# A change to a kernel

A Trainium2 kernel in raw Bass. Each change is traced through the code before it is run; then its result is given, and at the end why.

## The inputs

From the reference program:

~~~python
kernel_name = 'mk_seq_postln_d2_jaxref_r8_99eb1a'
~~~

The reference program's inputs, by name, type and shape:

~~~text
L0_attn_x: float32 [2, 1024, 128]
L0_attn_Wq: float32 [512, 128]
L0_attn_Wk: float32 [512, 128]
L0_attn_Wv: float32 [1024, 128]
L0_attn_Wg: float32 [1024, 128]
L0_attn_Wo: float32 [128, 1024]
L0_attn_gn_weight: float32 [1024]
L0_attn_gn_bias: float32 [1024]
L0_ffn_norm1_w: float32 [128]
L0_ffn_norm2_w: float32 [128]
L0_ffn_Wq: float32 [128, 128]
L0_ffn_Wdkv: float32 [64, 128]
L0_ffn_Wuk: float32 [128, 64]
L0_ffn_Wuv: float32 [128, 64]
L0_ffn_Wo: float32 [128, 128]
L0_ffn_ln_g: float32 [64]
L0_ffn_ln_b: float32 [64]
L0_ffn_gate_w: float32 [4, 128]
L0_ffn_gate_b: float32 [4]
L0_ffn_W1: float32 [4, 512, 128]
L0_ffn_b1: float32 [4, 512]
L0_ffn_W2: float32 [4, 128, 512]
L0_ffn_b2: float32 [4, 128]
L1_attn_Wq: float32 [128, 128]
L1_attn_bq: float32 [128]
L1_attn_Wk: float32 [128, 128]
L1_attn_bk: float32 [128]
L1_attn_Wv: float32 [128, 128]
L1_attn_bv: float32 [128]
L1_attn_Wo: float32 [128, 128]
L1_ffn_weight: float32 [128, 128]
~~~

## The kernel

This version passes the check below. Parts that the changes do not touch are left out, as marked.

~~~python
from contextlib import ExitStack
from itertools import accumulate
import concourse.bass as bass
from concourse import mybir
import numpy as np
F32 = mybir.dt.float32
BF16 = mybir.dt.bfloat16
I32 = mybir.dt.int32
U32 = mybir.dt.uint32
ALU = mybir.AluOpType
ACT = mybir.ActivationFunctionType
AX = mybir.AxisListType
P = 128
B, T = 2, 1024
NT = T // P
NTILE = B * NT
RH, RD, RV = 8, 64, 128
AH, AD = 16, 8
HG = 4
NG = AH // HG
NS = 3
VW = 32
KV = 64
# ... lines 24 to 26 left out
HALF = 64
Q_OF, K_OF = (0, 0, 0, 1, 1, 1, 2), (0, 1, 2, 0, 1, 2, 0)
NPROD = len(Q_OF)
SROWS = NPROD * AD
# ... lines 31 to 35 left out
QSCALE = AD ** -0.5
C = 512
QT = C // P
MAXIMA = HG * QT
O_LAG, N_LAG, Y_LAG = 2, 4, 6
SORTED = NT + NE - 1
# ... lines 42 to 83 left out
        step = HALF * k + lane[:, None] + 1
# ... lines 85 to 145 left out
        self.tensor, self.words, self.at, self.most = tensor, words, 0, 0
    def tile(self, *shape, dtype=F32, rows=P):
        n = int(np.prod(shape))
        words = n if dtype != BF16 else (n + 1) // 2
        a = self.tensor[0:rows, self.at:self.at + words]
        self.at += words
        self.most = max(self.most, self.at)
        assert self.at <= self.words, (self.at, self.words)
        if dtype != F32:
            a = a.bitcast(dtype)
        if len(shape) == 1:
            return a
        names = " ".join("abcde"[:len(shape)])
        sizes = {k: s for k, s in zip("abcde", shape)}
        return a.rearrange(f"p ({names}) -> p {names}", **sizes)
def build(nc, d, out, phases=5):
    ctx = ExitStack()
    with ctx:
        words = 52000
        A = Arena(ctx.enter_context(nc.sbuf_tensor("arena", [P, words], F32)), words)
        PS = ctx.enter_context(nc.psum_tensor("banks", [P, 8, 512], F32))
        def sem(name):
            return ctx.enter_context(nc.semaphore(name))
        def bank(b):
            return PS[:, b, :]
# ... lines 171 to 175 left out
        ys_dram = [nc.dram_tensor(f"expert_rows_{b}", [T + SORTED * P, P], F32, kind="Internal").ap() for b in range(B)]
        X = A.tile(NTILE, P)
        ident = A.tile(P)
# ... lines 179 to 181 left out
        mv = A.tile(NTILE, 2)
        newt = A.tile(2, 16)
        rstd = A.tile(16)
        epst = A.tile(2)
        sq = A.tile(P)
        xss, xrr, shift = A.tile(NTILE), A.tile(NTILE), A.tile(NTILE)
# ... lines 188 to 213 left out
        A.at = common_end
# ... lines 215 to 222 left out
        V = A.tile(B, NT, AH, VW)
# ... lines 224 to 231 left out
        kq = [[A.tile(C) for _ in range(2)] for _ in range(2)]
# ... lines 233 to 235 left out
        lat = osb[:, 0, :].rearrange("p (t e) -> p t e", e=KV)
        latT = [On[0:KV, 4 * c:4 * c + 4, :].rearrange("p t e -> p (t e)") for c in range(2)]
        lvar, lrs, ltmp = A.tile(NT), A.tile(NT), A.tile(NT)
        at = A.at
        A.at = turned_at
        hn_, hT = [A.tile(4, P) for _ in range(2)], [A.tile(C) for _ in range(2)]
# ... lines 242 to 247 stand in the diff
        norms, lnp = A.tile(2), A.tile(2, rows=KV)
        lst, lmv = A.tile(NT, 6), A.tile(NT, 2)
        latent_end = A.at
        wout = A.tile(P)
        table_at = A.at
# ... lines 253 to 258 stand in the diff
        h2T = A.tile(T)
# ... lines 260 to 265 stand in the diff
        assert A.at <= latent_end
        A.at = pick_at
        b1, gateb, steps = A.tile(NE * EM), A.tile(NE), A.tile(NT + SORTED + 1)
# ... lines 269 to 280 left out
        dve_step, pool_step, act_step = sem("dve_step"), sem("pool_step"), sem("act_step")
# ... lines 282 to 299 left out
        load2, x_ready, x_squared = sem("load_latent"), sem("x_ready"), sem("x_squared")
        counts = {}
        def chain(eng, s):
            def link(ins):
                counts[s.name] = counts.get(s.name, 0) + 1
                ins.then_inc(s, 1)
                eng.wait_ge(s, counts[s.name])
            return link
# ... lines 308 to 310 left out
        def rsqrt(eng, link, y, v, tmp):
            link(eng.tensor_scalar(y.bitcast(I32), v.bitcast(I32), -0.5, RSQRT_SEED, ALU.mult, ALU.add))
            for k in range(3):
                link(eng.scalar_tensor_tensor(out=tmp, in0=y, scalar=-0.5, in1=y, op0=ALU.mult, op1=ALU.mult))
                link(eng.tensor_tensor(tmp, tmp, v, ALU.mult))
                ins = eng.scalar_tensor_tensor(out=y, in0=tmp, scalar=1.5, in1=y, op0=ALU.add, op1=ALU.mult)
                if k < 2:
                    link(ins)
            return ins
        def root_of(eng, link, y, v, tmp):
            link(eng.tensor_tensor(y, v, epst[:, 1:2].to_broadcast(list(v.shape)), ALU.pow))
            link(eng.tensor_tensor(tmp, y, y, ALU.mult))
            link(eng.tensor_tensor(tmp, tmp, v, ALU.mult))
            link(eng.tensor_scalar(tmp, tmp, -0.5, 1.5, ALU.mult, ALU.add))
            return eng.tensor_tensor(y, y, tmp, ALU.mult)
# ... lines 326 to 336 left out
        def layer_norm(dve, link, eps, lo=0, hi=NTILE):
            v_ = nc.vector
            link(v_.tensor_scalar(rstd[:, lo:hi], mv[:, lo:hi, 1], eps, None, ALU.add))
            link(rsqrt(v_, link, newt[:, 1, lo:hi], rstd[:, lo:hi], newt[:, 0, lo:hi]))
            for i in range(lo, hi):
                ins = v_.tensor_scalar(X[:, i, :], X[:, i, :], mv[:, i, 0:1], newt[:, 1, i:i + 1],
                                       ALU.subtract, ALU.mult)
            return ins
        def squares_of_x(act, link, b):
            act.wait_ge(x_ready, b + 1)
            for i in range(b * NT, (b + 1) * NT):
                ins = nc.scalar.activation(sq, X[:, i, :], ACT.Square, accum_out=xss[:, i:i + 1])
                if i % NT < NT - 1:
                    link(ins)
                else:
                    ins.then_inc(x_squared, 1)
                    act.wait_ge(x_squared, b + 1)
# ... lines 354 to 596 left out
        def _(act):
# ... lines 598 to 604 left out
            for n in range(NTILE + 2):
# ... lines 606 to 630 left out
                if 0 <= i < NTILE:
                    act.wait_ge(g_done, i + 1)
                    ready(act, u_ready, i)
                    s_.activation(sig.rearrange("p s t -> p (s t)"), pair(0), ACT.Silu).then_inc(g_silu, 1)
                if n == NT + 3:
                    squares_of_x(act, link, 0)
            barrier(act, 1)
        load_gate, load_picks = sem("load_gate"), sem("load_picks")
# ... lines 639 to 644 stand in the diff
        KINDS = ("normed", "turned", "turned_copied", "q_made", "lat_made", "lat_normed", "lat_turned",
                 "lat_copied", "k_made", "v_made", "v_kept", "q_rot_done", "q_full", "q_part0", "q_rem",
                 "q_part1", "q_part2", "k_rot_done", "k_full", "k_part0", "k_rem", "k_part1", "k_part2")
        pj = {k: sem("p_" + k) for k in KINDS}
        part_stored = [[sem(f"{w}_parts_stored_{c}") for c in range(2)] for w in "qk"]
        PART_DMAS = (3, 3)
# ... lines 651 to 655 left out
        ring_full, ring_dve, ring_act = sem("ring_full"), sem("ring_used_by_dve"), sem("ring_used_by_act")
# ... lines 657 to 664 left out
        BLOCKS = 2 * B * NG
# ... lines 666 to 669 left out
        LOAD_AT = {7: (0, 3), 10: (1, 4), 11: (9, 12)}
        LEADS = (12, 12)
# ... lines 672 to 677 left out
        NU = len(us)
# ... lines 679 to 691 left out
        def experts_of(b):
            z = first_unit(2 * NG * (b + 1)) + 1 + Y_LAG
            one, two = 2 * b, 2 * b + 1
            pace, tile, end = ((4, 12, 17), (2, 15, 24))[b]
            at = [(-7, ("square", (b, 0))), (-6, ("square", (b, 1))), (0, ("square", (b, 2))), (1, ("square", (b, 3))),
# ... lines 697 to 699 left out
            for i in range(SORTED + 1):
                step = tile + min(i, SORTED - 1) // pace
                at += [(step, ("h", (b, i)))] * (i < SORTED) + [(step, ("y", (b, i - 1)))] * (i > 0)
                at += [(step + 1, ("put", (b, i - 1)))] * (i > 0)
# ... lines 704 to 712 stand in the diff
                scans.setdefault(scanned(u), []).append(u)
            for m in range(MS):
                end = first_unit(m + 1)
                after.setdefault(scanned(end - 1) + 1, []).extend([("M", m), ("split", m)])
                after.setdefault(end + 1 + O_LAG, []).append(("O", m))
                if m // 2 % NG == NG - 1:
# ... lines 719 to 724 stand in the diff
            for step, e in ((-10, ("L", 0)), (-10, ("L", 1)), (-9, ("W", 0)), (-8, ("T", 0)), (-7, ("T", 1)),
                            (-6, ("P", 0)), (-5, ("P", 1)), (-4, ("R", 0)), (-3, ("R", 1)),
                            (0, ("L", 2)), (2, ("Ta", 2)), (3, ("P", 2)), (4, ("R", 2))):
# ... lines 728 to 734 stand in the diff
                        seq.append(("S", (s, x)))
                    seq += pairs[x * len(pairs) // 2:(x + 1) * len(pairs) // 2]
                    if 0 < s <= NU:
# ... lines 738 to 745 stand in the diff
        by_act = list(accumulate(int(e[0] in BY_ACT or e[0] in BY_BOTH) for e in ring))
        def emptied(eng, r):
            if ring[r][0] not in BY_ACT:
                eng.wait_ge(ring_dve, by_dve[r])
            if ring[r][0] in BY_ACT or ring[r][0] in BY_BOTH:
                eng.wait_ge(ring_act, by_act[r])
# ... lines 752 to 758 stand in the diff
            return slice(i * P, (i + 1) * P)
        def attention():
            def ring_bank(r):
                return RING[r % len(RING)]
            @block.sync
            def _(sp):
                def store_parts(l, b):
                    for c in range(2):
                        cols = slice(c * C, (c + 1) * C)
# ... lines 768 to 821 left out
                def fetch_rows(b):
                    sp.wait_ge(ys_put[b], 16 * SORTED)
                    sp.wait_ge(x_summed, 2 * b)
                    rows = ys_dram[b][0:T].rearrange("(t p) o -> p t o", p=P)
# ... lines 826 to 839 left out
                store_parts(0, 0)
                for n in range(NG):
# ... lines 842 to 848 stand in the diff
                load_picks_of(0)
                for t, name in ((wqkv, "a_wqkv"), (bqk, "a_bqk")):
                    sp.dma_start(t, d[name]).then_inc(load4, 16)
                sp.dma_start(bv, d["a_bv"].to_broadcast([P, P])).then_inc(load4, 16)
# ... lines 853 to 858 stand in the diff
                load_all(8)
                load_all(9)
# ... lines 861 to 871 left out
                sp.dma_start(tw, d["t_w"]).then_inc(load5, 16)
            @block.gpsimd
# ... lines 874 to 883 stand in the diff
                        ready(pool, mrow[k % 2], PARTS * 16 * (k // 2))
                        link(g_.tensor_copy(part[0], nm1))
                        link(g_.tensor_tensor(nm2, nm1, part[0], ALU.subtract))
                        link(g_.tensor_copy(part[1], nm2))
                        g_.tensor_tensor(part[2], nm2, part[1], ALU.subtract).then_inc(m_split, 1)
# ... lines 889 to 891 left out
                        for i in range(PARTS):
                            rows = Qs[n % NS][SROWS + i:SROWS + i + HALF + 1:HALF, c].rearrange("r x (j q) -> r (x j) q", q=P)
# ... lines 894 to 899 stand in the diff
                        g_.tensor_tensor(hn[:, :, 0:P], U[:, t, :], spread(xrr[:, t], NT, P), ALU.mult) \
                          .then_inc(e_normed, 1)
                    elif kind == "sort":
                        pool.wait_ge(e_placed, k + 1)
                        pool.wait_ge(xs_cleared, 16 * B)
                        for t in range(NT):
                            g_.indirect_dma_start(xs_dram[k], bass.IndirectOffsetOnAxis(slot_i[:, t:t + 1], 0),
                                                  hn[:, t, :], None).then_inc(e_sorted[k], 16)
# ... lines 908 to 924 left out
                    elif kind == "root":
                        t = slice(k * NT, (k + 1) * NT)
                        pool.wait_ge(x_statted, 2 * (k + 1))
# ... lines 928 to 943 stand in the diff
                        parted(pool, "k_part1", k)
                        g_.tensor_tensor(parts[1][k % 2][:, 2, :], rem[1][k % 2], parts[1][k % 2][:, 1, :],
                                         ALU.subtract).then_inc(pj["k_part2"], 1)
                pool.wait_ge(load5, 16)
                g_.memset(ones, 1.0).then_inc(t_ones, 1)
# ... lines 949 to 955 stand in the diff
                for kind, k in order():
                    if kind in RINGED:
                        r = place[kind, k]
                        bk = bank(ring_bank(r))
                        if r >= len(RING):
                            emptied(pe, r - len(RING))
                    if kind == "A":
# ... lines 963 to 976 left out
                        first = ring_bank(r)
                        qc, qo = qt // QT, qt % QT * P
                        for par in range(2):
                            rows = slice(HALF * par, HALF * par + SROWS)
# ... lines 981 to 984 left out
                        for z, (one, two) in enumerate(terms):
                            for par in range(2):
# ... lines 987 to 992 stand in the diff
                        nc.tensor.transpose(bk[0:MAXIMA, 0:P], mx[k % 2][:, 0, :], ident).then_inc(ring_full, 1)
                    elif kind == "S":
# ... lines 995 to 1014 left out
                        for z in range(2 * diag):
                            for par in range(2):
                                rows = slice(HALF * par, HALF * (par + 1))
# ... lines 1018 to 1021 left out
                    elif kind == "V":
                        u, x = k
                        m, kt = us[u]
                        n, c = divmod(m, 2)
                        b, g = divmod(n % (B * NG), NG)
                        if x == 0:
# ... lines 1028 to 1033 stand in the diff
                        o = max(lo - c * C, x * C // 2)
                        end = (x + 1) * C // 2
                        for h in range(HG if o < end else 0):
# ... lines 1037 to 1123 left out
                        nc.tensor.matmul(bk, wqkv[:, "qk".index(kind), :], hT1[k % 2], start=True, stop=True) \
# ... lines 1125 to 1149 left out
            def _(act):
                link = chain(act, act_step)
                s_ = nc.scalar
                for kind, k in order():
# ... lines 1154 to 1168 left out
                    elif kind == "V":
                        u, x = k
                        m, kt = us[u]
                        if x == 1 and kt == tiles(m) - 1:
                            act.wait_ge(av_done, u + 1)
                            if m >= 2:
                                act.wait_ge(ring_full, place["O", m - 2] + 1)
                            s_.activation(osb[:, m % 2, :], bank(AV_BANK), ACT.Copy).then_inc(o_copied, 1)
                    elif kind == "square":
                        b, q = k
                        taken(act, "Y", (b, q // 2))
                        for i in range(b * NT + 2 * q, b * NT + 2 * q + 2):
                            ins = s_.activation(sq, U[:, i, :], ACT.Square, accum_out=xss[:, i:i + 1])
                            if i % 2 == 0:
# ... lines 1183 to 1188 stand in the diff
                        ready(act, m_split, k)
                        s_.activation(nm1, bank(ring_bank(r))[0:MAXIMA, 0:P], ACT.Copy, scale=-1.0).then_inc(ring_act, 1)
                    elif kind == "H":
                        r = place[kind, k]
                        act.wait_ge(ring_full, r + 1)
                        act.wait_ge(load_gate, 64)
                        s_.activation(h2T[:, k[1] * C:(k[1] + 1) * C], bank(ring_bank(r)), ACT.Copy,
                                      scale=enorm[:, 1:2]).then_inc(ring_act, 1)
                    elif kind == "x":
# ... lines 1198 to 1201 left out
                        s_.activation(hsT[:, g * C:g * C + w], bank(ring_bank(r))[:, 0:w], ACT.Copy,
                                      scale=enorm[:, 1:2]).then_inc(ring_act, 1)
                    elif kind == "h":
                        b, i = k
                        r = place[kind, k]
                        act.wait_ge(ring_full, r + 1)
                        act.wait_ge(e_biased, b + 1)
                        for z in range(EM // 2):
                            cols = slice(z * P, (z + 1) * P)
                            ins = s_.activation(hid[i % 2][:, cols], bank(ring_bank(r))[:, cols], ACT.Relu,
                                                bias=b1_of[:, i, z:z + 1])
                        ins.then_inc(ring_act, 1)
# ... lines 1214 to 1229 stand in the diff
                        r = place[kind, k]
                        act.wait_ge(ring_full, r + 1)
                        s_.activation(t_xT[:, QT * k:QT * (k + 1), :], bank(ring_bank(r)).rearrange("p (t o) -> p t o", t=QT),
                                      ACT.Copy).then_inc(ring_act, 1)
                    elif kind in ("L", "R") and k >= B:
                        act.wait_ge(x2_shift if kind == "L" else t_shift, k - B + 1)
                        for i in range(QT * k + QT // 2, QT * (k + 1)):
                            ins = s_.activation(X[:, i, :], X[:, i, :], ACT.Identity, scale=newt[:, 1, i:i + 1],
# ... lines 1238 to 1245 stand in the diff
                        s_.activation(parts[0][k % 2][:, 1, :], rem[0][k % 2], ACT.Copy).then_inc(pj["q_part1"], 1)
            @block.vector
            def _(dve):
# ... lines 1249 to 1254 left out
                for kind, k in order():
                    if kind in RINGED and kind not in BY_ACT:
                        r = place[kind, k]
                        bk = bank(ring_bank(r))
# ... lines 1259 to 1366 left out
                    elif kind == "scale":
                        dve.wait_ge(x_rooted, k // 2 + 1)
                        for i in range(k * QT, (k + 1) * QT):
                            ins = v_.tensor_scalar(X[:, i, :], X[:, i, :], mv[:, i, 0:1], newt[:, 1, i:i + 1],
                                                   ALU.subtract, ALU.mult)
# ... lines 1372 to 1381 stand in the diff
                        parted(dve, "q_part1", k)
                        v_.tensor_tensor(parts[0][k % 2][:, 2, :], rem[0][k % 2], parts[0][k % 2][:, 1, :],
                                         ALU.subtract).then_inc(pj["q_part2"], 1)
                    elif kind == "v":
                        b, c = divmod(k, 2)
                        v_.tensor_tensor(V[:, b, 4 * c:4 * c + 4, :, 0:AD],
                                         bk.rearrange("p (t h e) -> p t h e", t=4, e=AD),
                                         bv.rearrange("p (h e) -> p h e", e=AD).unsqueeze(1)
                                         .to_broadcast([P, 4, AH, AD]), ALU.add).then_inc(ring_dve, 1)
# ... lines 1391 to 1418 left out
                    elif kind == "L":
# ... lines 1420 to 1427 left out
                        for i in range(lo, lo + QT // 2 if k >= B else hi):
                            ins = v_.tensor_scalar(X[:, i, :], X[:, i, :], mv[:, i, 0:1], newt[:, 1, i:i + 1],
                                                   ALU.subtract, ALU.mult)
# ... lines 1431 to 1446 stand in the diff
        def projector(eng):
            def wait(kind, m):
                if m >= 0:
                    eng.wait_ge(pj[kind], m + 1)
# ... lines 1451 to 1463 stand in the diff
            wait(x + "_part0", m)
            wait(x + "_part1", m - 2)
            wait(x + "_part2", m - 2)
            made(e_.tensor_tensor(rem[w][m % 2], kq[w][m % 2], parts[w][m % 2][:, 0, :], ALU.subtract), x + "_rem")
        def second_part(wait, made, w, m):
            x = "qk"[w]
            wait(x + "_rem", m)
            made(nc.scalar.activation(parts[w][m % 2][:, 1, :], rem[w][m % 2], ACT.Copy), x + "_part1")
        def third_part(e_, wait, made, w, m):
            x = "qk"[w]
            wait(x + "_part1", m)
            made(e_.tensor_tensor(parts[w][m % 2][:, 2, :], rem[w][m % 2], parts[w][m % 2][:, 1, :],
                                  ALU.subtract), x + "_part2")
        def load_ones(sp):
            for k in range(NS):
                for r in range(2):
                    k_rows = Ks[k][HALF * r + SROWS:HALF * r + EROWS].rearrange("p x t -> p (x t)").bitcast(F32)
# ... lines 1481 to 1486 stand in the diff
            nc.gpsimd.memset(pads[:, :, 1:VW - AD], 0.0).then_inc(padded, 1)
        def latent_projections():
            @block.sync
            def _(sp):
                load_ones(sp)
            @block.gpsimd
# ... lines 1493 to 1499 stand in the diff
                        x = "qk"[w]
                        wait("q_rot_done" if w == 0 else "k_rot_done", m)
                        wait(x + "_rem", m - 2)
                        made(g_.tensor_tensor(kq[w][m % 2], rot1[w], rot2[w], ALU.add), kind)
                    elif kind == "k_rem":
                        first_rest(g_, wait, made, 1, m)
                    elif kind == "k_part2":
                        third_part(g_, wait, made, 1, m)
            @block.tensor
            def _(pe):
                wait, made = projector(pe)
                pe.wait_ge(load2, 160)
                for kind, m in schedule():
                    c = m % 2
                    if kind == "turned":
                        wait("normed", m)
                        wait("turned_copied", m - 1)
# ... lines 1517 to 1519 left out
                    elif kind == "q_made":
                        wait("turned_copied", m)
                        wait("q_rot_done", m - 1)
                        for z in range(2):
# ... lines 1524 to 1531 stand in the diff
                        made(ins, kind)
                    elif kind == "lat_turned":
                        wait("lat_normed", m // 2)
                        wait("lat_copied", m - 1)
# ... lines 1536 to 1538 left out
                    elif kind == "k_made":
                        wait("lat_copied", m)
# ... lines 1541 to 1551 left out
            def _(act):
                s_ = nc.scalar
                wait, made = projector(act)
                link = chain(act, act_step)
# ... lines 1556 to 1564 stand in the diff
                    elif kind == "lat_copied":
                        wait("lat_turned", m)
                        wait("v_made", m - 2)
                        made(s_.activation(latT[c], bank(7)[0:KV, :], ACT.Identity, scale=lnp[:, 0:1],
                                           bias=lnp[:, 1:2]), kind)
                    elif kind == "v_kept":
                        wait("v_made", m)
                        act.wait_ge(padded, 1)
# ... lines 1573 to 1579 stand in the diff
            def _(dve):
                v_ = nc.vector
                wait, made = projector(dve)
                link = chain(dve, dve_step)
# ... lines 1584 to 1598 stand in the diff
                            ins = v_.tensor_scalar(hn_[c][:, t, :], X[:, i, :], xrr[:, i:i + 1], None, ALU.mult)
                        made(ins, kind)
                    elif kind == "lat_normed":
                        wait("lat_made", 2 * m + 1)
# ... lines 1603 to 1667 left out
~~~

## The check

Each version is built for the chip and then run in the instruction-level simulator with its race detector on. The run must end, and the outputs must be finite and agree with the reference within bounds. A version can fail by a data race, a semaphore race, a deadlock, NaN or inf, wrong values, a read of memory that it has not written, or a refusal by the build. The simulator fills memory that was never written with NaN and refuses most reads of bytes that still belong to an earlier tile. The race detector takes semaphore waits and drains, with what follows from them, as order. Queue order serves between TensorE's matmuls and transposes, except in the row-tile case below; on another engine it does not order a compute instruction's write after an earlier compute instruction's read, whatever the distance. It also counts as data races, when nothing orders them, two engines on one PSUM bank and 32-partition quadrant, reads included; two matmuls from different row tiles of one tiling mode into one bank and quadrant; and two Pool instructions in which different Q7 cores both read or both write the same 16 partitions, the cores being counted from each operand's start partition. A wait on an engine's compute instruction covers its earlier compute instructions. Most reads of SBUF or PSUM bytes last written under another tensor's name are refused, padding included.

## Change 1, to the kernel above

~~~diff
--- before.py
+++ after.py
@@ -242,6 +242,8 @@
         rot1, rot2 = ([A.tile(C) for _ in range(2)] for _ in range(2))
         assert A.at <= turned_at + PROBS * HG * C
         A.at = max(at, retention_end)
+        lst1, lmv1 = A.tile(4, 6), [A.tile(4, 2) for _ in range(2)]
+        lvar1, lrs1, ltmp1 = ([A.tile(4) for _ in range(2)] for _ in range(3))
         latent_at = A.at
         wq2, wuk2 = A.tile(2, P), A.tile(2, P, rows=KV)
         wdkv, wuv = A.tile(KV), A.tile(P, rows=KV)
@@ -253,6 +255,7 @@
         tab_cos, tab_sin = A.tile(T), A.tile(T)
         A.at = table_at
         w1 = [A.tile(HID) for _ in range(W1S)]
+        batch1_at = A.at
         xs, hsT, hid = A.tile(SORTED, P + 1), A.tile(SORTED * P), [A.tile(HID) for _ in range(2)]
         hn = A.tile(NT, P + 1)
         yg_at = A.at
@@ -260,6 +263,12 @@
         A.at = yg_at
         yg = A.tile(NT, P)
         b2, w2, token, bqs = A.tile(NE * P), A.tile(NE * EM, P), A.tile(NT), A.tile(1)
+        A.at = batch1_at
+        hn1, hTb = [A.tile(4, P) for _ in range(2)], [A.tile(C) for _ in range(2)]
+        lat1 = [A.tile(4, KV) for _ in range(2)]
+        latT1 = [A.tile(C, rows=KV) for _ in range(2)]
+        raw = [[A.tile(C) for _ in range(2)] for _ in range(2)]
+        assert A.at <= yg_at + T
         A.at = latent_at
         wqkv, bqk, bv = A.tile(3, P), A.tile(2), A.tile(P)
         gate, enorm = A.tile(NE), A.tile(2)
@@ -639,6 +648,8 @@
         load_w1s = [sem(f"load_w1_{z}") for z in range(W1S)]
         load4, load5 = sem("load_biased"), sem("load_ternary")
         bias_scaled = sem("bias_scaled")
+        n1_scaled, n1_made = sem("batch1_scaled"), sem("batch1_normed")
+        lat_statted, lat_rooted, lat_ready = sem("lat_statted"), sem("lat_rooted"), sem("lat_ready")
         x2_shift, x2_late = sem("x2_shift"), sem("x2_late")
         t_shift, t_late = sem("t_shift"), sem("t_late")
         u_squared, x2_ready = sem("u_squared"), sem("x2_ready")
@@ -704,9 +715,20 @@
             at += [(end, ("sum", b)), (end + 1, ("stat", (b, 0))), (end + 2, ("stat", (b, 1))), (end + 2, ("root", b))]
             for c, k in enumerate((one, two)):
                 at += [(end + 4 + d + c, (kind, k)) for d, kind in (
-                    (0, "scale"), (1, "D"), (2, "q"), (2, "q_part0"), (2, "k"), (2, "k_part0"), (3, "q_rem"), (3, "k_rem"),
-                    (4, "q_part1"), (4, "k_part1"), (5, "q_part2"), (5, "k_part2"), (6, "v"))]
+                    (0, "scale"), (1, "D"), (2, "q"), (2, "k"), (6, "v"))]
+                at += [(end + 4 + d + c, (x + kind, 4 + k)) for d, kind in (
+                    (2, "_part0"), (3, "_rem"), (4, "_part1"), (5, "_part2")) for x in "qk"]
             return [(z + d, e) for d, e in at]
+        def batch1_projections():
+            first = -LEADS[0]
+            at = [(first - 3, ("hn", m)) for m in (2, 3)] + [(first - 2, ("T0", m)) for m in (2, 3)]
+            at += [(first - 1, (kind, m)) for m in (2, 3) for kind in ("Q", "lat", "q_rot", "ls")]
+            for m in (2, 3):
+                z = first + 2 + 2 * (m - 2)
+                at += [(z, ("ln", m)), (z + 1, ("KL", m)), (z + 2, ("K", m)), (z + 2, ("V0", m)), (z + 2, ("k_rot", m))]
+                at += [(z + 2 + d, ("q" + kind, m)) for d, kind in ((0, "_part0"), (1, "_rem"), (2, "_part1"), (3, "_part2"))]
+                at += [(z + 4 + d, ("k" + kind, m)) for d, kind in ((0, "_part0"), (1, "_rem"), (2, "_part1"), (3, "_part2"))]
+            return at
         def order():
             after, scans = {}, {}
             for u in range(NU):
@@ -719,6 +741,8 @@
                     bc = (m // 2 // NG, m % 2)
                     after.setdefault(end + 1 + N_LAG, []).append(("N", bc))
                     after.setdefault(end + 1 + Y_LAG, []).append(("Y", bc))
+            for step, e in batch1_projections():
+                after.setdefault(step, []).append(e)
             for b in range(B):
                 for step, e in experts_of(b):
                     after.setdefault(step, []).append(e)
@@ -728,7 +752,7 @@
                 after.setdefault(NU + step, []).append(e)
             assert max(map(len, scans.values())) <= HG // 2
             seq = []
-            for s in range(min(scans), NU + Y_LAG + 2):
+            for s in range(min(after), NU + Y_LAG + 2):
                 pairs = [("A", (u, x)) for u in scans.get(s, []) for x in range(2)]
                 for x in range(2):
                     if 0 <= s < NU:
@@ -738,8 +762,8 @@
                         seq.append(("V", (s - 1, x)))
                 seq += sorted(after.get(s, []), key=lambda e: (e[0] != "put") + (e[0] == "split"))
             return seq + [("L", 3), ("Ta", 3), ("P", 3), ("R", 3)]
-        RINGED = "A M O N Y W T Ta P H G C x h y D k q v".split()
-        BY_ACT, BY_BOTH = "M H x k q Ta".split(), "h"
+        RINGED = "A M O N Y W T Ta P H G C x h y D k q v T0 Q lat KL K V0".split()
+        BY_ACT, BY_BOTH = "M H x k q Ta T0 Q lat KL K V0".split(), "h"
         ring = [e for e in order() if e[0] in RINGED]
         place = {e: r for r, e in enumerate(ring)}
         by_dve = list(accumulate(int(e[0] not in BY_ACT) for e in ring))
@@ -752,7 +776,8 @@
         def taken(eng, kind, k):
             emptied(eng, place[kind, k])
         def parted(eng, kind, m):
-            eng.wait_ge(pj[kind], B * 2 + m + 1)
+            if m >= 0:
+                eng.wait_ge(pj[kind], m + 1)
         def scored(m):
             return HG * first_unit(m + 1)
         def rows_of(b, i):
@@ -842,7 +867,7 @@
                     load_all(n)
                 store_parts(0, 1)
                 load_all(4)
-                sp.wait_ge(pj["v_kept"], 4)
+                taken(sp, "V0", 3)
                 for t, src in ((gate, d["e_gate"]), (enorm, d["k_norm"]), (w2, d["e_w2"])):
                     sp.dma_start(t, src).then_inc(load_gate, 16)
                 sp.dma_start(b2, d["e_b2"].to_broadcast([P, NE * P])).then_inc(load_gate, 16)
@@ -853,6 +878,7 @@
                 load_all(5)
                 load_all(6)
                 load_all(7)
+                parted(sp, "k_full", 3)
                 route(0, first_unit(10) + 6)
                 fetch_rows(0)
                 store_parts(1, 0)
@@ -874,10 +900,22 @@
             def _(pool):
                 g_ = nc.gpsimd
                 link = chain(pool, pool_step)
-                pool.wait_ge(load2, 160)
-                link(g_.tensor_copy(hn[:, :, P].bitcast(U32), token.bitcast(U32)))
                 for kind, k in order():
-                    if kind == "split":
+                    if kind in ("q_rot", "k_rot"):
+                        w = "qk".index(kind[0])
+                        cols = slice((k - 2) * C, (k - 1) * C)
+                        taken(pool, "QK"[w], k)
+                        link(g_.tensor_tensor(raw[w][0], raw[w][0], tab_cos[:, cols], ALU.mult))
+                        link(g_.tensor_tensor(raw[w][1], raw[w][1], tab_sin[:, cols], ALU.mult))
+                        parted(pool, "qk"[w] + "_rem", k - 2)
+                        parted(pool, "qk"[w] + "_part0", k - 2)
+                        g_.tensor_tensor(kq[w][k % 2], raw[w][0], raw[w][1], ALU.add).then_inc(pj["qk"[w] + "_full"], 1)
+                    elif kind == "ls":
+                        c = k - 2
+                        pool.wait_ge(lat_statted, c + 1)
+                        link(g_.tensor_scalar(lvar1[c], lmv1[c][:, :, 1], 1e-5, None, ALU.add))
+                        root_of(g_, link, lrs1[c], lvar1[c], ltmp1[c]).then_inc(lat_rooted, 1)
+                    elif kind == "split":
                         n, c = divmod(k, 2)
                         part = [nmp[k % 2][:, i, :] for i in range(PARTS)]
                         taken(pool, "M", k)
@@ -894,6 +932,9 @@
                             g_.dma_start(rows, nmp[k % 2][:, i, :]).then_inc(mrow[k % 2], 16)
                     elif kind == "norm":
                         t = slice(k * NT, (k + 1) * NT)
+                        if k == 0:
+                            taken(pool, "V0", 3)
+                            link(g_.tensor_copy(hn[:, :, P].bitcast(U32), token.bitcast(U32)))
                         pool.wait_ge(u_squared, 4 * (k + 1))
                         link(g_.tensor_scalar(xss[:, t], xss[:, t], 1.0 / P, 1e-6, ALU.mult, ALU.add))
                         link(root_of(g_, link, xrr[:, t], xss[:, t], newt[:, 0, t]))
@@ -928,16 +969,18 @@
                         link(g_.tensor_scalar(rstd[:, t], mv[:, t, 1], 1e-5, None, ALU.add))
                         root_of(g_, link, newt[:, 1, t], rstd[:, t], newt[:, 0, t]).then_inc(x_rooted, 1)
                     elif kind == "k_part0":
-                        taken(pool, "k", k)
-                        stored_wait(pool, 1, 1, k)
+                        if k < 4:
+                            parted(pool, "k_full", k)
+                        else:
+                            taken(pool, "k", k - 4)
+                        stored_wait(pool, 1, k)
                         g_.tensor_copy(parts[1][k % 2][:, 0, :], kq[1][k % 2]).then_inc(pj["k_part0"], 1)
                     elif kind == "k_part1":
                         parted(pool, "k_rem", k)
                         g_.tensor_copy(parts[1][k % 2][:, 1, :], rem[1][k % 2]).then_inc(pj["k_part1"], 1)
                     elif kind == "k_rem":
                         parted(pool, "k_part0", k)
-                        if k >= 2:
-                            parted(pool, "k_part1", k - 2)
+                        parted(pool, "k_part1", k - 2)
                         g_.tensor_tensor(rem[1][k % 2], kq[1][k % 2], parts[1][k % 2][:, 0, :],
                                          ALU.subtract).then_inc(pj["k_rem"], 1)
                     elif kind == "k_part2":
@@ -949,7 +992,7 @@
             @block.tensor
             def _(pe):
                 for kind in ("q_full", "k_full", "v_kept"):
-                    pe.wait_ge(pj[kind], 4)
+                    pe.wait_ge(pj[kind], 2)
                 pe.wait_ge(load["mask"], 16)
                 steer = [None] * B
                 why = "a count of at most 3 of 3 comparisons, times 512"
@@ -987,6 +1030,36 @@
                                 rows = slice(HALF * par, HALF * (par + 1))
                                 ins = nc.tensor.matmul(bank(first + par)[:, o:o + P], masks[rows, one, :],
                                                        masks[rows, two, :], start=False, stop=z == len(terms) - 1)
+                        ins.then_inc(ring_full, 1)
+                    elif kind == "T0":
+                        pe.wait_ge(n1_made, k - 1)
+                        for t in range(4):
+                            ins = nc.tensor.transpose(bk[:, t * P:(t + 1) * P], hn1[k - 2][:, t, :], ident)
+                        ins.then_inc(ring_full, 1)
+                    elif kind in ("Q", "K"):
+                        taken(pe, "T0" if kind == "Q" else "KL", k)
+                        for z in range(2):
+                            if kind == "Q":
+                                ins = nc.tensor.matmul(bank(ring_bank(r) + z), wq2[:, z, :], hTb[k - 2], start=True, stop=True)
+                            else:
+                                ins = nc.tensor.matmul(bank(ring_bank(r) + z), wuk2[:, z, :], latT1[k - 2], start=True, stop=True)
+                        ins.then_inc(ring_full, 1)
+                    elif kind == "lat":
+                        taken(pe, "T0", k)
+                        for t in range(4):
+                            ins = nc.tensor.matmul(bk[:, t * KV:(t + 1) * KV], hTb[k - 2][:, t * P:(t + 1) * P], wdkv,
+                                                   start=True, stop=True)
+                        ins.then_inc(ring_full, 1)
+                    elif kind == "KL":
+                        pe.wait_ge(lat_ready, k - 1)
+                        for t in range(4):
+                            ins = nc.tensor.transpose(bk[0:KV, t * P:(t + 1) * P], lat1[k - 2][:, t, :], ident)
+                        ins.then_inc(ring_full, 1)
+                    elif kind == "V0":
+                        taken(pe, "KL", k)
+                        for t in range(4):
+                            ins = nc.tensor.matmul(bk[:, t * P:(t + 1) * P], latT1[k - 2][:, t * P:(t + 1) * P], wuv,
+                                                   start=True, stop=True)
                         ins.then_inc(ring_full, 1)
                     elif kind == "M":
                         pe.wait_ge(mx_ready, k + 1)
@@ -1028,6 +1101,8 @@
                             pe.wait_ge(exp_done, HG * (u + 1))
                             if kt == 0:
                                 ready(pe, o_copied, m)
+                                if m < BLOCKS and b and g == 0:
+                                    taken(pe, "V0", 3)
                                 if m >= BLOCKS and g == 0:
                                     taken(pe, "v", 2 * b + 1)
                         lo, hi = queries(m, kt)
@@ -1183,6 +1258,39 @@
                                 link(ins)
                         ins.then_inc(u_squared, 1)
                         act.wait_ge(u_squared, 4 * b + q + 1)
+                    elif kind == "hn":
+                        act.wait_ge(n1_scaled, k - 1)
+                        for t in range(4):
+                            i = 4 * k + t
+                            ins = s_.activation(hn1[k - 2][:, t, :], X[:, i, :], ACT.Copy, scale=xrr[:, i:i + 1])
+                        ins.then_inc(n1_made, 1)
+                    elif kind == "T0":
+                        act.wait_ge(ring_full, place[kind, k] + 1)
+                        s_.activation(hTb[k - 2], bank(ring_bank(place[kind, k])), ACT.Copy, scale=norms[:, 0:1]) \
+                          .then_inc(ring_act, 1)
+                    elif kind in ("Q", "K"):
+                        w = "QK".index(kind)
+                        r = place[kind, k]
+                        act.wait_ge(ring_full, r + 1)
+                        if k == 3:
+                            parted(act, "qk"[w] + "_full", k - 1)
+                        for z in range(2):
+                            ins = s_.activation(raw[w][z], bank(ring_bank(r) + z), ACT.Copy, scale=1.0 if w else QSCALE)
+                        ins.then_inc(ring_act, 1)
+                    elif kind == "lat":
+                        act.wait_ge(ring_full, place[kind, k] + 1)
+                        s_.activation(lat1[k - 2].rearrange("p t e -> p (t e)"), bank(ring_bank(place[kind, k]))[:, 0:4 * KV],
+                                      ACT.Copy).then_inc(ring_act, 1)
+                    elif kind == "KL":
+                        act.wait_ge(ring_full, place[kind, k] + 1)
+                        s_.activation(latT1[k - 2], bank(ring_bank(place[kind, k]))[0:KV, :], ACT.Identity, scale=lnp[:, 0:1],
+                                      bias=lnp[:, 1:2]).then_inc(ring_act, 1)
+                    elif kind == "V0":
+                        c = k - 2
+                        act.wait_ge(ring_full, place[kind, k] + 1)
+                        s_.activation(V[:, 1, 4 * c:4 * c + 4, :, 0:AD].rearrange("p t h e -> p (t h) e"),
+                                      bank(ring_bank(place[kind, k])).rearrange("p (x e) -> p x e", e=AD), ACT.Copy) \
+                          .then_inc(ring_act, 1)
                     elif kind == "M":
                         r = place[kind, k]
                         act.wait_ge(ring_full, r + 1)
@@ -1214,16 +1322,14 @@
                     elif kind == "k":
                         r = place[kind, k]
                         act.wait_ge(ring_full, r + 1)
-                        if k >= 2:
-                            parted(act, "k_rem", k - 2)
+                        parted(act, "k_rem", k + 2)
                         s_.activation(kq[1][k % 2], bank(ring_bank(r)), ACT.Identity, bias=bqk[:, 1:2]) \
                           .then_inc(ring_act, 1)
                     elif kind == "q":
                         r = place[kind, k]
                         act.wait_ge(ring_full, r + 1)
                         act.wait_ge(bias_scaled, 1)
-                        if k >= 2:
-                            parted(act, "q_rem", k - 2)
+                        parted(act, "q_rem", k + 2)
                         s_.activation(kq[0][k % 2], bank(ring_bank(r)), ACT.Identity, bias=bqs, scale=QSCALE) \
                           .then_inc(ring_act, 1)
                     elif kind == "Ta":
@@ -1238,8 +1344,11 @@
                                                 bias=shift[:, i:i + 1])
                         ins.then_inc(x2_late if kind == "L" else t_late, 1)
                     elif kind == "q_part0":
-                        taken(act, "q", k)
-                        stored_wait(act, 1, 0, k)
+                        if k < 4:
+                            parted(act, "q_full", k)
+                        else:
+                            taken(act, "q", k - 4)
+                        stored_wait(act, 0, k)
                         s_.activation(parts[0][k % 2][:, 0, :], kq[0][k % 2], ACT.Copy).then_inc(pj["q_part0"], 1)
                     elif kind == "q_part1":
                         parted(act, "q_rem", k)
@@ -1372,10 +1481,26 @@
                         ins.then_inc(x1_ready, 1)
                     elif kind == "D":
                         v_.tensor_copy(hT1[k % 2], bk).then_inc(ring_dve, 1)
+                    elif kind == "ls":
+                        c = k - 2
+                        taken(dve, "lat", k)
+                        for t in range(4):
+                            ins = v_.bn_stats(lst1[:, t, :], lat1[c][:, t, :])
+                        link(ins)
+                        for t in range(4):
+                            ins = v_.bn_aggr(lmv1[c][:, t, :], lst1[:, t, :])
+                        ins.then_inc(lat_statted, 1)
+                        dve.wait_ge(lat_statted, c + 1)
+                    elif kind == "ln":
+                        c = k - 2
+                        dve.wait_ge(lat_rooted, c + 1)
+                        for t in range(4):
+                            ins = v_.tensor_scalar(lat1[c][:, t, :], lat1[c][:, t, :], lmv1[c][:, t, 0:1], lrs1[c][:, t:t + 1],
+                                                   ALU.subtract, ALU.mult)
+                        ins.then_inc(lat_ready, 1)
                     elif kind == "q_rem":
                         parted(dve, "q_part0", k)
-                        if k >= 2:
-                            parted(dve, "q_part1", k - 2)
+                        parted(dve, "q_part1", k - 2)
                         v_.tensor_tensor(rem[0][k % 2], kq[0][k % 2], parts[0][k % 2][:, 0, :],
                                          ALU.subtract).then_inc(pj["q_rem"], 1)
                     elif kind == "q_part2":
@@ -1431,16 +1556,11 @@
                         ins.then_inc(x2_ready, 1)
                         dve.wait_ge(x2_ready, k + 1)
         order0 = """
-            normed:0 turned:0 normed:1 x_normed:1 turned_copied:0 x_squared:1 q_made:0 turned:1 q_rot_done:0
-            normed:2 lat_made:0 turned_copied:1 q_full:0 q_made:1 q_part0:0 lat_made:1 q_rot_done:1 normed:3
-            turned:2 lat_normed:0 q_full:1 q_part0:1 turned_copied:2 turned:3 q_made:2 turned_copied:3
-            lat_turned:0 q_rot_done:2 lat_made:2 lat_copied:0 q_rem:0 q_made:3 q_part1:0 q_rem:1 q_full:2
-            q_part2:0 q_part1:1 lat_made:3 q_part2:1 k_made:0 q_rot_done:3 lat_turned:1 k_rot_done:0 q_full:3
-            v_made:0 lat_copied:1 lat_normed:1 k_full:0 q_part0:2 k_made:1 k_part0:0 v_kept:0 k_rem:0 k_part1:0
-            k_part2:0 k_rot_done:1 lat_turned:2 v_made:1 lat_copied:2 k_full:1 lat_turned:3 k_part0:1 k_made:2
-            lat_copied:3 k_rem:1 v_kept:1 k_rot_done:2 k_part1:1 q_part0:3 k_part2:1 k_made:3 k_full:2 v_made:2
-            k_part0:2 k_rot_done:3 v_kept:2 q_rem:2 v_made:3 k_full:3 q_rem:3 v_kept:3 k_rem:2 k_part0:3
-            k_part1:2 k_rem:3 k_part2:2 k_part1:3 q_part1:2 q_part1:3 q_part2:2 k_part2:3 q_part2:3
+            normed:0 turned:0 turned_copied:0 normed:1 lat_made:0 turned:1 turned_copied:1 lat_made:1
+            q_made:0 q_made:1 lat_normed:0 q_rot_done:0 lat_turned:0 q_full:0 lat_copied:0 lat_turned:1 k_made:0
+            lat_copied:1 q_part0:0 v_made:0 k_rot_done:0 k_full:0 k_made:1 v_made:1 q_rot_done:1 k_rot_done:1 q_full:1
+            k_part0:0 k_full:1 v_kept:0 q_part0:1 k_part0:1 k_rem:0 q_rem:0 k_rem:1 q_rem:1 k_part1:0 q_part1:0
+            k_part1:1 q_part1:1 v_kept:1 q_part2:0 k_part2:0 q_part2:1 k_part2:1
         """
         def schedule():
             return [(k, int(m)) for k, m in (item.split(":") for item in order0.split())]
@@ -1451,13 +1571,13 @@
             def made(ins, kind):
                 ins.then_inc(pj[kind], 1)
             return wait, made
-        def stored_wait(eng, layer, w, m):
-            if layer * 4 + m >= 2:
-                eng.wait_ge(part_stored[w][m % 2], 16 * PART_DMAS[w] * (layer * B + m // 2))
-        def first_part(eng, wait, made, layer, w, m):
+        def stored_wait(eng, w, i):
+            if i >= 2:
+                eng.wait_ge(part_stored[w][i % 2], 16 * PART_DMAS[w] * (i // 2))
+        def first_part(eng, wait, made, w, m):
             x = "qk"[w]
             wait(x + "_full", m)
-            stored_wait(eng, layer, w, m)
+            stored_wait(eng, w, m)
             made(nc.scalar.activation(parts[w][m % 2][:, 0, :], kq[w][m % 2], ACT.Copy), x + "_part0")
         def first_rest(e_, wait, made, w, m):
             x = "qk"[w]
@@ -1481,6 +1601,20 @@
                     q_rows = Qs[k][HALF * r + MROWS:HALF * r + EROWS].rearrange("p c x t -> p (c x t)").bitcast(F32)
                     sp.dma_start(k_rows, d["c_krows"]).then_inc(ones_loaded, 16)
                     sp.dma_start(q_rows, d["c_qrows"]).then_inc(ones_loaded, 16)
+        def normalise_batch1(link):
+            g_ = nc.gpsimd
+            t = slice(NT, NTILE)
+            link(g_.tensor_scalar(rstd[:, t], mv[:, t, 1], 1e-5, None, ALU.add))
+            link(root_of(g_, link, newt[:, 1, t], rstd[:, t], newt[:, 0, t]))
+            link(g_.tensor_tensor(xss[:, t], newt[:, 1, t], newt[:, 1, t], ALU.mult))
+            link(g_.tensor_tensor(xss[:, t], xss[:, t], mv[:, t, 1], ALU.mult))
+            link(g_.tensor_scalar(xss[:, t], xss[:, t], 1e-6, None, ALU.add))
+            link(root_of(g_, link, xrr[:, t], xss[:, t], newt[:, 0, t]))
+            for c in range(2):
+                for i in range(NT + QT * c, NT + QT * (c + 1)):
+                    ins = g_.tensor_scalar(X[:, i, :], X[:, i, :], mv[:, i, 0:1], newt[:, 1, i:i + 1],
+                                           ALU.subtract, ALU.mult)
+                ins.then_inc(n1_scaled, 1)
         def pad_values(pool):
             pads = V[:, :, :, :, AD:VW].rearrange("p b t h e -> p (b t h) e")
             nc.gpsimd.memset(pads[:, :, 0:1], 1.0)
@@ -1493,7 +1627,10 @@
             def _(pool):
                 g_ = nc.gpsimd
                 wait, made = projector(pool)
+                link = chain(pool, pool_step)
+                normalise_batch1(link)
                 pad_values(pool)
+                pool.wait_ge(load2, 160)
                 for kind, m in schedule():
                     if kind in ("q_full", "k_full"):
                         w = "qk".index(kind[0])
@@ -1524,8 +1661,6 @@
                             ins = nc.tensor.matmul(bank(1 + z), wq2[:, z, :], hT[c], start=True, stop=True)
                         made(ins, kind)
                     elif kind == "lat_made":
-                        if m == 2:
-                            wait("lat_normed", 0)
                         for t in range(4):
                             ins = nc.tensor.matmul(bank(3)[:, (4 * c + t) * KV:(4 * c + t + 1) * KV],
                                                    hT[c][:, t * P:(t + 1) * P], wdkv, start=True, stop=True)
@@ -1556,9 +1691,7 @@
                 act.wait_ge(load2, 160)
                 for kind, m in schedule():
                     c = m % 2
-                    if kind == "x_squared":
-                        squares_of_x(act, link, m)
-                    elif kind == "turned_copied":
+                    if kind == "turned_copied":
                         wait("turned", m)
                         wait("lat_made", m - 2)
                         made(s_.activation(hT[c], bank(0), ACT.Copy, scale=norms[:, 0:1]), kind)
@@ -1573,7 +1706,7 @@
                         made(s_.activation(V[:, m // 2, 4 * c:4 * c + 4, :, 0:AD].rearrange("p t h e -> p (t h) e"),
                                            bank(6).rearrange("p (x e) -> p x e", e=AD), ACT.Copy), kind)
                     elif kind in ("q_part0", "k_part0"):
-                        first_part(act, wait, made, 0, "qk".index(kind[0]), m)
+                        first_part(act, wait, made, "qk".index(kind[0]), m)
                     elif kind in ("q_part1", "k_part1"):
                         second_part(wait, made, "qk".index(kind[0]), m)
             @block.vector
@@ -1584,15 +1717,7 @@
                 dve.wait_ge(load2, 160)
                 for kind, m in schedule():
                     b, c = divmod(m, 2)
-                    if kind == "x_normed":
-                        layer_norm(dve, link, 1e-5, NT, NTILE).then_inc(x_ready, 1)
-                        dve.wait_ge(x_ready, B)
-                    elif kind == "normed":
-                        if m == 2:
-                            dve.wait_ge(x_squared, b + 1)
-                            t = slice(b * NT, (b + 1) * NT)
-                            link(v_.tensor_scalar(xss[:, t], xss[:, t], 1.0 / P, 1e-6, ALU.mult, ALU.add))
-                            link(rsqrt(v_, link, xrr[:, t], xss[:, t], newt[:, 0, t]))
+                    if kind == "normed":
                         wait("turned", m - 2)
                         for t in range(4):
                             i = 4 * m + t
~~~

### Trace

1. Hunks in order.
- Arena: small `lst1, lmv1, lvar1, lrs1, ltmp1` before `latent_at`; `hn1, hTb, lat1, latT1, raw` overlaid from `batch1_at`, the start of `xs`.
- Semaphores `n1_scaled, n1_made, lat_statted, lat_rooted, lat_ready`.
- Schedule: `batch1_projections`; layer-1 part events renumbered `4 + k`; `order()` starts at `min(after)`; kinds `T0 Q lat KL K V0` join `RINGED` and `BY_ACT`.
- `parted` loses its `B * 2` offset. sp waits on V0 3 and `k_full` 3.
- Pool: `q_rot`, `k_rot`, `ls`; the token copy moves into `norm`; k-part waits change.
- PE: initial counts 2 instead of 4, six branches, a wait before batch 1's V. ACT and DVE: matching branches.
- Latent phase: `order0` cut to m = 0, 1; batch-1 layer norm goes to Pool in `normalise_batch1`; `x_normed` and `x_squared` removed; `stored_wait` loses `layer`.

2. Space. Growth before `latent_at` is 24 + 16 + 24 = 64 words. The overlay takes 1024 + 1024 + 512 + 1024 + 2048 = 5632 words, and `assert A.at <= yg_at + T` bounds it. The arena total cannot be formed, since most tiles are left out.

3. Renumbering. Layer 1 old: `B * 2 + m + 1` with m 0..3 gives 5..8. New: index 4..7 plus 1 gives 5..8. For "q", old k = 2 waited `q_rem` 5; new `k + 2` gives 5. For k = 0 the wait is now 3, which protects `kq[0][0]` of index 2. `stored_wait` at i = 4: 48 * 2 = 96, the old layer * B + 0 = 2 times 48. These agree.

4. Counts of `q_full`: the latent phase gives 2 (Pool), `q_rot` 2 and 3 give 3 and 4, also Pool. `k_part0` changes engine: ACT for 0 and 1, Pool from 2. Could Pool's third increment precede ACT's second? `k_part0` 2 stands at first+6 before `k_rot` 3 in the list, so `k_rot` 3's wait does not help. But latent `k_rem:1` runs on Pool through `first_rest`, whose source for the same wait form is `_part0` of m, giving 2; Pool's `third_part` for 1 likewise waits `k_part1` 2. No mixed increments.

5. Can `order()` deadlock? first = -12. Steps: hn 2,3 at -15; T0 at -14; Q2 lat2 q_rot2 ls2 Q3 lat3 q_rot3 ls3 at -13; ln2 -10; KL2 -9; K2 V0 2 k_rot2 -8; ln3 -8; KL3 -7; K3 V0 3 k_rot3 -6. ACT at Q3 waits `q_full` 3, from Pool's q_rot2, which waits for ACT's Q2 and for the latent phase's `q_rem` 1 and `q_part0` 1. DVE ls3 needs lat3, after Q3 on ACT. KL2 needs `lat_ready` 1 from ln2, which needs `lat_rooted` 1 from Pool's ls2. K3 needs `k_full` 3 from k_rot2 at -8. Every printed wait names an event earlier in the list. q_part0 2 at -8 waits `part_stored` 48, filled by `store_parts(0, 0)`, sp's first store, which needs latent parts only.

6. Shortened `order0`. PE: turned0, lat_made0, turned1, lat_made1, q_made0, q_made1 (needs q_rot_done 0). DVE: normed0, normed1, lat_normed0 (needs lat_made 2, already issued before q_made on PE), q_rot_done0. Then lat_turned0, lat_copied0, lat_turned1, k_made0, v_made0, k_made1 (needs k_rot_done 0). ACT meets k_part0:0 before v_kept:0; that needs k_made0, ahead of any PE stall there. It drains.

7. PSUM at the hand-over. PE waits `q_full`, `k_full`, `v_kept` at 2. Banks 1, 2 were read before `q_full`; bank 6 before `v_kept`; banks 0 and 7 by earlier ACT instructions, covered by `v_kept`; bank 3 by lat_normed0, upstream of k_made. Q and K write `ring_bank(r) + z`, the same pair that "A" uses as `bank(first + par)`. One `ring_full` and one `ring_act` increment per event, on the last instruction; the ring counts match.

8. Batch-1 normalisation on Pool. Operands are all SBUF. The value var * rstd² is the mean square of the normalised row, and 1e-6 is added to it as before, so `xrr` equals the former result without the squares pass. Each dependent step goes through `link`. `n1_scaled` is 1 after tiles 8..11 and 2 after 12..15; ACT waits k - 1 = 1, 2. DVE's later uses of X follow through hn, T0, lat and `ls`. Removed `x_ready` = 2 and `x_squared` = 2 have no printed waiter left.

9. `raw` reuse. ACT Q3 overwrites `raw[0]` after `q_full` 3, which Pool's add of q_rot2 raises. The in-place multiplies are linked. `kq` is overwritten after `_rem` and `_part0` of k - 2, its two readers. For `rem[0]`, DVE's own q_part2 read must precede q_rem k: q_rem k waits q_part0 k, which waits the store, which must follow q_part2. `store_parts`' own waits are left out.

10. Later tenants of the overlay. Pool writes `hn` after `taken(pool, "V0", 3)`, covering ACT and PE. Pool's own read of `raw` in k_rot 3 is not linked; Pool queue order would not cover it, but `parted(pool, "k_full", k)` in k_part0 3 waits that add before `norm`. The `h2T` writes come after `norm` through `e_normed`. `parted(sp, "k_full", 3)` stands before `route`, guarding `w1` over `tab_cos`, `tab_sin`, and `xs`. `wqkv`, `gate`, `enorm` over `wq2`, `wuk2`, `wdkv` follow `taken(sp, "V0", 3)`; V0 3 is the last ring event of batch 1 and ACT's wait for it covers K3.

11. Is `tab_sin` clear of `hn1`? The tables take 2048 words from `table_at`; `hn1` starts at `table_at + W1S * HID`. W1S and HID are left out, so this stays open; a product below 2048 would let `hn1` overwrite sines before `q_rot`. Also left out is the source of the `xs_cleared` transfers.

12. V. V0 writes `V[:, 1, ..., 0:AD]`, pads write AD onward, disjoint. PE reads batch 1 first at m = 8 and there executes `taken(pe, "V0", 3)` under `b and g == 0`, kt = 0. Later batch-1 blocks follow on PE's queue.

13. Statistics. `lst1` is rewritten for c = 1 after DVE waited `lat_statted` 1 behind the aggregates. `ln` waits `lat_rooted`, and bn_stats' reads of `lat1` are behind `link`. Shapes: KL output [64, 128] times 4, 512 columns, one bank; `lat` fills 256 columns with independent start=True groups, none accumulating across.

14. No printed line yields a fault. The riskiest new access is the reading of `tab_cos`/`tab_sin` and `raw` in the attention phase over memory with later owners; `parted(sp, "k_full", 3)` and `parted(pool, "k_full", k)` close it, leaving only the unseen W1S * HID and clearing source. The forecast is that it should pass.

Verdict before the run: it passes the check (chance of passing: 71 in 100).

### Result

The version failed with a data race.

~~~text
RaceCondition: Single-core race (core 0)
WRITE(arena) without proper synchronization with prior op READ(arena) which is PE instruction #1079, but this WRITE is only synchronized with PE instructions through #1078.
Prior Instruction I-2816 :  PE Matmult out=[dt.float32@banks_set+1536:[[4096, 128], [1, 64]]] in=[dt.float32@arena_set+39949:[[52000, 128], [1, 64]], dt.float32@arena_set+15077:[[52000, 128], [1, 128]]] start_tensor_calc=True stop_tensor_calc=True tile_size=(128, 128) tile_position=(0, 0) 
Current Instruction I-2868 : ACT Activation wait:S[p_turned]>=1 out=[dt.float32@arena_set+15077:[[52000, 128], [1, 512]]] in=[dt.float32@banks_set:[[4096, 128], [1, 512]], 0, dt.float32@arena_set+40141:[[52000, 128], [1, 1]], 0] func=ActivationFunctionType.Copy  update:S[p_turned_copied]++1
~~~

## Trying a fix

PE #1079 is the first matmul of `lat_made:0`: it writes `bank(3)` (+1536) and reads `wdkv` at +39949 and `hT[0]` at +15077. The ACT write is `turned_copied:0`, `hT[0]` from `bank(0)`; its wait `p_turned` >= 1 covers PE only through #1078, the last transpose. The PE branch `lat_made` waits for no copy. The old `order0` put `q_made:0`, with its `wait("turned_copied", m)`, before `lat_made:0`, and likewise for later m. The new string moves both `lat_made` events ahead of `q_made:0`, so either may read `hT` before its copy. A repair must order each copy before its projection. A wait in the `lat_made` branch mends both m and keeps the new order. Every printed `lat_turned`, `k_made` and `q_made` keeps its own wait.

~~~diff
--- before.py
+++ after.py
@@ -1662,4 +1662,5 @@
                         made(ins, kind)
                     elif kind == "lat_made":
+                        wait("turned_copied", m)
                         for t in range(4):
                             ins = nc.tensor.matmul(bank(3)[:, (4 * c + t) * KV:(4 * c + t + 1) * KV],
~~~

The wait orders ACT's write of `hT[c]` before the PE reads, for both m. It cannot deadlock: `turned_copied` m needs only `turned` m, which stands earlier on PE, and its other wait has a negative index. No space or count changes. The remaining risk is a fault hidden behind this early one: the product `W1S * HID` against 2048, the source of the `xs_cleared` transfers, and left-out waits that relied on the old order. A pass is somewhat more likely than not. Chance of passing: 66 in 100.

The patched version passed the check.

The pass confirms the missing order before `lat_made` and brings out no second fault; the patched version was not run on a chip. The wait cures the fault: PE holds only until the copy that it reads. The wait for m = 1 was not tested alone. Calling #1078 "the last transpose" rests on left-out lines. Moving each `lat_made` behind its `q_made` in `order0`, with nothing else moved, would not serve: `q_made:1` waits for `q_rot_done:0`, which DVE (by the trace; its branch is left out) reaches only after `lat_normed:0`, and that waits for `lat_made:1`, so the engines would deadlock. `q_rot_done:0` would have to stand before `lat_normed:0` as well, as it did in the old string.

## Why change 1 failed

The rule is read-after-write order between engines: PE must wait until ACT has filled `hT[c]`. Before the change, the wait in the `q_made` branch, earlier on PE's queue for every m, protected `lat_made` as well. A chip would be harmed: the Trainium skill's page "Trainium Architecture — The Big Picture" says that engines run in parallel and synchronize only through semaphores, so the matmul could read old bytes as `hT`.

The trace in hindsight. Step 6 went wrong. It wrote the PE order as "turned0, lat_made0, turned1, lat_made1, q_made0, q_made1" and tested it only for deadlock, closing with "It drains." It noted what `q_made1`, `lat_normed0` and `k_made1` need, but never asked what `lat_made0` waits for before it reads `hT[0]`. Comparing the positions of `lat_made` and `q_made` in the removed and the added `order0`, and then reading the `lat_made` branch for a wait, would have been enough.

Step 14's "No printed line yields a fault" falls with it. The doubt about `W1S * HID` in step 11 was not what the message reports, and the patched version passes with that layout unchanged. Step 1 also miscounts: the PE hunk adds five branches, not six, since one serves both `Q` and `K`; nothing rested on it.

To carry over. When a static schedule list is reordered, recheck for each moved entry which wait on its engine covers each operand it reads; a branch with no wait of its own may have been living on the wait of an entry that used to precede it.
